# A change to a kernel

A Trainium2 kernel in Tile for eight cores. Each change is traced through the code before it is run; then its result is given, and at the end why.

## The inputs

From the reference program:

~~~python
kernel_name = 'mk_adaln_d1_jaxref_r8_846b46'
_drawn_inputs = setup_float32
def setup_float32(seed: int=0):
    np.random.seed(seed)
    _w = jnp.asarray
    def _L0_attn_setup():
        import jax, jax.numpy as jnp
        import numpy as np
        N_FILTERS = 128
        N_HEADS = 16
        key = jax.random.key(0)
        k1, k2, k3 = jax.random.split(key, 3)
        x = jax.random.normal(k1, (8, 128, N_FILTERS), dtype=jnp.float32)
        w_qkv = jax.random.normal(k2, (N_FILTERS, N_FILTERS * 3), dtype=jnp.float32) * (0.02 / N_FILTERS) ** 0.5
        w_out = jax.random.normal(k3, (N_FILTERS, N_FILTERS), dtype=jnp.float32) * (0.02 / N_FILTERS) ** 0.5
        return {'x': x, 'w_qkv': w_qkv, 'w_out': w_out}
    _L0_attn_in = _L0_attn_setup()
    def _L0_ffn_setup():
        import jax, jax.numpy as jnp
        import numpy as np
        TOP_K = 2
        EPS = 1e-20
        def _moe(x, w_router, w_gate, w_up, w_down):
            B, S, D = x.shape
            E = w_router.shape[1]
            xf = x.reshape(-1, D)
            T = xf.shape[0]
            scores = jax.nn.softmax(xf @ w_router, axis=-1)
            topk_w, topk_idx = jax.lax.top_k(scores, TOP_K)
            topk_w = topk_w / (jnp.sum(topk_w, axis=-1, keepdims=True) + EPS)
            comb = jnp.zeros((T, E), dtype=xf.dtype).at[jnp.arange(T)[:, None], topk_idx].set(topk_w)
            g = jnp.einsum('td,edh->eth', xf, w_gate)
            u = jnp.einsum('td,edh->eth', xf, w_up)
            h = jax.nn.silu(g) * u
            out_e = jnp.einsum('eth,ehd->etd', h, w_down)
            y = jnp.einsum('etd,te->td', out_e, comb)
            return y.reshape(B, S, D)
        key = jax.random.key(0)
        ks = jax.random.split(key, 5)
        B, S, D, E, H = (2, 256, 128, 8, 176)
        sd = 1.0 / np.sqrt(D)
        sh = 1.0 / np.sqrt(H)
        return {'x': jax.random.normal(ks[0], (B, S, D), dtype=jnp.float32), 'w_router': jax.random.normal(ks[1], (D, E), dtype=jnp.float32) * sd, 'w_gate': jax.random.normal(ks[2], (E, D, H), dtype=jnp.float32) * sd, 'w_up': jax.random.normal(ks[3], (E, D, H), dtype=jnp.float32) * sd, 'w_down': jax.random.normal(ks[4], (E, H, D), dtype=jnp.float32) * sh}
    _L0_ffn_in = _L0_ffn_setup()
    _L0_c = _w((lambda *s: np.random.randn(*s).astype(np.float32) * 0.05)(8, 128))
    _L0_wmod = _w((lambda *s: np.random.randn(*s).astype(np.float32) * 0.05)(128, 6 * 128) * 128 ** (-0.5))
    _d = {'L0_attn_x': _L0_attn_in['x'], 'L0_attn_w_qkv': _L0_attn_in['w_qkv'], 'L0_attn_w_out': _L0_attn_in['w_out'], 'L0_ffn_w_router': _L0_ffn_in['w_router'], 'L0_ffn_w_gate': _L0_ffn_in['w_gate'], 'L0_ffn_w_up': _L0_ffn_in['w_up'], 'L0_ffn_w_down': _L0_ffn_in['w_down'], 'L0_c': _L0_c, 'L0_wmod': _L0_wmod}
    _x0 = _d['L0_attn_x']
    _d['L0_attn_x'] = jax.random.normal(jax.random.fold_in(jax.random.key(0), 1), (8, 512, 128), dtype=_x0.dtype)
    del _x0
    return _d
def setup_float32(seed=0):
    import zlib
    import numpy as np
    out = dict(_drawn_inputs(seed))
    spreads = {}
    factors = {'L0_attn_w_qkv': 22.25, 'L0_attn_w_out': 22.821}
    for name, (base, spread) in spreads.items():
        noise = np.random.default_rng([zlib.crc32(name.encode()), seed]).standard_normal(out[name].shape)
        drawn = base * np.exp(spread * noise) if base else spread * noise
        out[name] = jnp.asarray(drawn.astype(out[name].dtype))
    for name, factor in factors.items():
        out[name] = (out[name] * factor).astype(out[name].dtype)
    return out
def setup_inputs():
    return {k: jnp.asarray(v).astype(jnp.bfloat16) for k, v in setup_float32(0).items()}
~~~

## The kernel

This version passes the check below.

~~~python
from contextlib import ExitStack
import concourse.bass as bass
from concourse import mybir
from concourse.kernels.custom_comms.operand import get_peer_info
from concourse.libnrt import PhysicalAddress, logical_to_physical_core_id
F32 = mybir.dt.float32
BF16 = mybir.dt.bfloat16
ACT = mybir.ActivationFunctionType
OP = mybir.AluOpType
PSUM = bass.MemoryType.PSUM
N = 512
D = 128
H = 16
E = 8
HID = 176
NJ = E * HID // 128
EPS = 1e-5
SCALE = 128.0 ** -0.5
LIMIT = (60.0 / SCALE) ** 2
def input_shard_spec():
    mesh = ("core_a", "core_b", "hbm")
    return {"L0_attn_x": (mesh, None, None), "L0_c": (mesh, None)}
def pieces():
    out = []
    for j in range(NJ):
        lo, hi = j * 128, (j + 1) * 128
        for e in range(lo // HID, (hi - 1) // HID + 1):
            a, b = max(lo, e * HID), min(hi, (e + 1) * HID)
            out.append((j, e, a - lo, b - lo, a - e * HID, b - e * HID))
    return out
CHUNKS = ((0, 0, 128), (1, 0, 128), (2, 0, 128), (3, 0, 128))
SHIPS = ((0, 3), (3, 4))
SPRIO = 4
SPREAD = 2
OTHER = {
    100, 104, 121, 158, 174, 175, 225, 232, 235, 236, 237, 244, 272, 288, 294, 295, 296,
}
ORDER = (
    0, 70, 2, 71, 4, 72, 1, 5, 7, 3, 73, 8, 10, 74, 6, 75, 11, 13, 77, 9, 78, 76, 14, 79, 16, 12, 80, 17, 19, 15,
    299, 81, 82, 20, 22, 83, 18, 105, 84, 23, 21, 113, 25, 125, 114, 106, 126, 85, 28, 115, 26, 127, 93, 107, 29,
    128, 24, 108, 94, 129, 109, 31, 130, 87, 131, 110, 34, 132, 116, 32, 133, 101, 27, 111, 95, 134, 35, 102, 300,
    96, 135, 37, 30, 136, 97, 38, 40, 137, 86, 103, 138, 36, 33, 88, 98, 104, 112, 43, 41, 89, 139, 119, 147, 90,
    44, 91, 99, 92, 140, 42, 46, 39, 120, 100, 148, 142, 45, 49, 47, 117, 179, 180, 149, 50, 181, 150, 52, 151,
    182, 118, 141, 183, 48, 163, 53, 55, 121, 155, 143, 184, 185, 51, 164, 152, 122, 58, 54, 56, 186, 156, 187,
    165, 153, 123, 124, 188, 166, 144, 59, 61, 154, 189, 157, 145, 62, 159, 190, 64, 167, 160, 191, 158, 192, 57,
    60, 168, 193, 67, 171, 65, 161, 169, 68, 162, 170, 146, 194, 66, 201, 206, 63, 172, 195, 202, 69, 203, 207,
    211, 239, 240, 204, 208, 196, 212, 241, 242, 205, 216, 209, 243, 197, 217, 210, 252, 245, 173, 213, 218, 244,
    246, 198, 253, 247, 214, 254, 248, 219, 174, 221, 215, 249, 256, 199, 226, 220, 222, 250, 257, 255, 200, 227,
    251, 175, 223, 228, 283, 267, 275, 258, 224, 176, 285, 229, 269, 225, 268, 277, 276, 287, 259, 177, 271, 270,
    231, 178, 230, 260, 261, 278, 279, 262, 232, 272, 233, 284, 273, 274, 280, 282, 281, 234, 263, 286, 235, 264,
    288, 291, 290, 289, 265, 236, 266, 237, 292, 238, 293, 301, 294, 295, 296, 297, 298, 302,
)
class Op:
    def __init__(self, eng, dur, deps, emit, prio, takes=False, shared=False, alt=None):
        self.alt = alt
        self.eng, self.dur, self.deps, self.emit, self.prio, self.takes = eng, dur, deps, emit, prio, takes
        self.shared = shared
        self.start = self.end = None
        self.freed_by = None
def kernel(tc, ins, outs):
    nc = tc.nc
    x_d, c_d = ins["L0_attn_x"], ins["L0_c"]
    out = outs[0]
    with ExitStack() as st:
        cp = st.enter_context(tc.tile_pool(name="const", bufs=1))
        wk = st.enter_context(tc.tile_pool(name="work", bufs=4))
        pp = st.enter_context(tc.tile_pool(name="probs", bufs=3))
        ps_s = st.enter_context(tc.tile_pool(name="ps_s", bufs=2, space=PSUM))
        ps_av = st.enter_context(tc.tile_pool(name="ps_av", bufs=1, space=PSUM))
        ps_m = st.enter_context(tc.tile_pool(name="ps_m", bufs=3, space=PSUM))
        xs = cp.tile([128, 4, D], BF16, name="xs")
        nc.sync.dma_start(out=xs[:], in_=x_d[0].rearrange("(p j) d -> p j d", p=128))
        cT = cp.tile([128, 1], BF16, name="cT")
        nc.scalar.dma_start(out=cT[:], in_=c_d[:, :].rearrange("o k -> k o"))
        wmod = cp.tile([128, 6 * D], BF16, name="wmod")
        nc.scalar.dma_start(out=wmod[:], in_=ins["L0_wmod"][:, :])
        wqkv = cp.tile([128, 3 * D], BF16, name="wqkv")
        nc.sync.dma_start(out=wqkv[:], in_=ins["L0_attn_w_qkv"][:, :])
        wo = cp.tile([128, D], BF16, name="wo")
        nc.sync.dma_start(out=wo[:], in_=ins["L0_attn_w_out"][:, :])
        wr = cp.tile([128, E], BF16, name="wr")
        nc.sync.dma_start(out=wr[:], in_=ins["L0_ffn_w_router"][:, :])
        wg = cp.tile([128, E, HID], BF16, name="wg")
        nc.sync.dma_start(out=wg[:], in_=ins["L0_ffn_w_gate"].rearrange("e d h -> d e h"))
        wu = cp.tile([128, E, HID], BF16, name="wu")
        nc.sync.dma_start(out=wu[:], in_=ins["L0_ffn_w_up"].rearrange("e d h -> d e h"))
        ET = mybir.EngineType
        st.enter_context(tc.manual_schedule(engines={ET.PE, ET.Activation, ET.DVE, ET.Pool}))
        junk = cp.tile([128, 512], BF16, name="junk")
        nc.vector.memset(junk[:], 0.0)
        ident = cp.tile([128, 128], BF16, name="ident")
        nc.gpsimd.memset(ident[:], 1.0)
        nc.gpsimd.affine_select(out=ident[:], in_=ident[:], pattern=[[-1, 128]], compare_op=OP.is_equal,
                                fill=0.0, base=0, channel_multiplier=1)
        nhalf = cp.tile([128, 4], F32, name="nhalf")
        nc.gpsimd.memset(nhalf[:], -0.5)
        mask = cp.tile([128, 8], F32, name="mask")
        nc.gpsimd.memset(mask[:], 1.0)
        nc.gpsimd.affine_select(out=mask[:], in_=mask[:], pattern=[[-8, 8]], compare_op=OP.is_ge,
                                fill=0.0, base=0, channel_multiplier=1)
        nc.gpsimd.affine_select(out=mask[:], in_=mask[:], pattern=[[8, 8]], compare_op=OP.is_ge,
                                fill=0.0, base=7, channel_multiplier=-1)
        ind = cp.tile([128, 8], F32, name="ind")
        nc.gpsimd.memset(ind[:], 1.0)
        nc.gpsimd.affine_select(out=ind[:], in_=ind[:], pattern=[[-1, 8]], compare_op=OP.is_equal,
                                fill=0.0, base=-64, channel_multiplier=1)
        blk = cp.tile([64, 32], BF16, name="blk")
        nc.gpsimd.memset(blk[:], 0.0)
        nc.gpsimd.tensor_copy(out=blk[:, 0:8], in_=mask[0:64, :])
        P = pieces()
        qT = cp.tile([128, 2, N], BF16, name="qT")
        nc.vector.memset(qT[64:128], 0.0)
        kT = cp.tile([128, 2, N], BF16, name="kT")
        nc.vector.memset(kT[64:128], 0.0)
        wd = cp.tile([128, len(P), D], BF16, name="wd")
        vt = cp.tile([128, 4, H, 9], BF16, name="vt")
        tc_ = cp.tile([128, 1], F32, name="tc_")
        nc.scalar.activation(out=tc_[:], in_=cT[:], func=ACT.Tanh, scale=0.5)
        ch = cp.tile([128, 1], F32, name="ch")
        nc.gpsimd.tensor_scalar(out=ch[:], in0=cT[:], scalar1=0.5, scalar2=None, op0=OP.mult)
        s1 = cp.tile([128, 128], BF16, name="s1")
        nc.scalar.activation(out=s1[:], in_=tc_[:].to_broadcast([128, 128]), func=ACT.Identity, scale=ch[:], bias=ch[:])
        warm = ps_s.tile([128, 512], F32, tag="s", name="warm")
        for i in range(7):
            nc.tensor.matmul(warm[:], lhsT=junk[:, 0:128], rhs=junk[:], start=True, stop=True)
        pmod = ps_m.tile([128, 512], F32, tag="m", name="pmod")
        for j in range(6):
            nc.tensor.matmul(pmod[:, j:j + 1], lhsT=wmod[:, j * D:(j + 1) * D], rhs=s1[:, 0:1], start=True, stop=True)
        for i, j in enumerate((2, 5)):
            nc.tensor.matmul(pmod[:, 128 * (i + 1):128 * (i + 2)], lhsT=s1[:], rhs=wmod[:, j * D:(j + 1) * D],
                             start=True, stop=True)
        for i in range(2):
            nc.tensor.matmul(warm[:], lhsT=junk[:, 0:128], rhs=junk[:], start=True, stop=True)
        st1 = cp.tile([128, 4, 6], F32, name="st1")
        mv1 = cp.tile([128, 4, 2], F32, name="mv1")
        ve1 = cp.tile([128, 4], F32, name="ve1")
        rs1 = cp.tile([128, 4], F32, name="rs1")
        for u in range(2):
            for t in (2 * u, 2 * u + 1):
                nc.vector.bn_stats(out=st1[:, t, :], in_=xs[:, t, :])
            for t in (2 * u, 2 * u + 1):
                nc.vector.bn_aggr(out=mv1[:, t, :], in_=st1[:, t, :])
            sl = slice(2 * u, 2 * u + 2)
            nc.vector.tensor_scalar(out=ve1[:, sl], in0=mv1[:, sl, 1], scalar1=EPS, scalar2=None, op0=OP.add)
            nc.gpsimd.tensor_tensor(out=rs1[:, sl], in0=ve1[:, sl], in1=nhalf[:, sl], op=OP.pow)
        xn = cp.tile([128, 4, D], BF16, name="xn1")
        ptr = [ps_m.tile([128, 256], BF16, tag="m", name="ptr") for _ in range(2)]
        modT = cp.tile([128, 6], F32, name="modT")
        m1 = cp.tile([128, 6], F32, name="m1")
        for t in range(4):
            if t == 2:
                nc.vector.tensor_copy(out=modT[:], in_=pmod[:, 0:6])
                nc.vector.tensor_scalar(out=m1[:], in0=modT[:], scalar1=1.0, scalar2=None, op0=OP.add)
            nc.vector.tensor_scalar(out=xn[:, t, :], in0=xs[:, t, :], scalar1=mv1[:, t, 0:1], scalar2=rs1[:, t:t + 1],
                                    op0=OP.subtract, op1=OP.mult)
            nc.tensor.transpose(ptr[t // 2][:, t % 2 * 128:(t % 2 + 1) * 128], xn[:, t, :], ident[:])
            for i in range((0, 2, 0, 3)[t]):
                nc.tensor.matmul(warm[:], lhsT=junk[:, 0:128], rhs=junk[:], start=True, stop=True)
        pm = cp.tile([128, 256], F32, name="pm")
        nc.scalar.copy(out=pm[:], in_=pmod[:, 128:384])
        hT = cp.tile([128, N], BF16, name="hT")
        nc.scalar.activation(out=hT[:, 0:256], in_=ptr[0][:], func=ACT.Identity, scale=m1[:, 1:2],
                             bias=modT[:, 0:1])
        nc.vector.tensor_scalar(out=hT[:, 256:512], in0=ptr[1][:], scalar1=m1[:, 1:2], scalar2=modT[:, 0:1],
                                op0=OP.mult, op1=OP.add)
        km = cp.tile([128, H, N], BF16, name="km")
        def mask_k(h):
            nc.vector.tensor_scalar(out=km[:, h, :], in0=kT[:, h // 8, :], scalar1=mask[:, h % 8:h % 8 + 1],
                                    scalar2=ind[:, h % 8:h % 8 + 1], op0=OP.mult, op1=OP.add)
        def project_qk(base, hf, name):
            t = ps_m.tile([128, 512], F32, tag="m", name=name)
            nc.tensor.matmul(t[0:64, :], lhsT=wqkv[:, base + hf * 64:base + (hf + 1) * 64], rhs=hT[:], start=True, stop=True)
            return t
        pk = project_qk(D, 0, "pk0")
        nc.vector.tensor_copy(out=kT[0:64, 0, :], in_=pk[0:64, :])
        pq = project_qk(0, 0, "pq0")
        nc.scalar.copy(out=qT[0:64, 0, :], in_=pq[0:64, :])
        for h in range(2):
            mask_k(h)
        pv = ps_m.tile([128, 512], F32, tag="m", name="pv")
        for t in range(4):
            nc.tensor.matmul(pv[:, t * 128:(t + 1) * 128], lhsT=hT[:, t * 128:(t + 1) * 128], rhs=wqkv[:, 2 * D:3 * D],
                             start=True, stop=True)
        nc.gpsimd.memset(vt[:, :, :, 8:9], 1.0)
        nc.gpsimd.memset(wd[:], 0.0)
        for i, (j, e, a, b, ha, hb) in enumerate(P):
            nc.sync.dma_start(out=wd[a:b, i, :], in_=ins["L0_ffn_w_down"][e, ha:hb, :])
        nc.scalar.copy(out=vt[:, :, :, 0:8], in_=pv[:].rearrange("p (t h e) -> p t h e", t=4, h=H))
        pk1 = project_qk(D, 1, "pk1")
        pq1 = project_qk(0, 1, "pq1")
        nc.scalar.copy(out=qT[0:64, 1, :], in_=pq1[0:64, :])
        C = 128
        HG = 2
        NG = H // HG
        NC = N // C
        wgf = wg[:].rearrange("p e h -> p (e h)")
        wuf = wu[:].rearrange("p e h -> p (e h)")
        gab = cp.tile([128, 256], F32, name="gab")
        sgn = cp.tile([128, 256], F32, name="sgn")
        wog = cp.tile([128, D], BF16, name="wog")
        gbh = cp.tile([128, 128], F32, name="gbh")
        wdg = cp.tile([128, len(P), D], BF16, name="wdg")
        sg, avs = {}, {}
        bank = ps_av.tile([128, 512], F32, name="bank")
        groups = [(ci, g) for ci, (_, _, n) in enumerate(CHUNKS) for g in range(H * n // 256)]
        def scores(G, s=None):
            ci, g = groups[G]
            tj, p0, n = CHUNKS[ci]
            hg = 256 // n
            if s is None:
                s = ps_s.tile([128, hg, 4, n], F32, tag="s", name="s")
            for i in range(hg):
                h = g * hg + i
                for kb in range(4):
                    nc.tensor.matmul(s[:, i, kb, :], lhsT=km[:, h, kb * 128:(kb + 1) * 128],
                                     rhs=qT[:, h // 8, tj * 128 + p0:tj * 128 + p0 + n], start=True, stop=True)
            sg[G] = s
        def probs(G, p=None):
            n = CHUNKS[groups[G][0]][2]
            p = p or pp.tile([128, 256 // n, 4, n], BF16, tag="p", name="p")
            nc.scalar.activation(out=p[:], in_=sg[G][:], func=ACT.Exp, scale=SCALE)
            sg[G] = p
        def values(G):
            ci, g = groups[G]
            n = CHUNKS[ci][2]
            hg = 256 // n
            if g == 0:
                avs[ci] = bank[0:n, 0:H * 9].rearrange("p (h e) -> p h e", h=H)
            for i in range(hg):
                h = g * hg + i
                for kb in range(4):
                    nc.tensor.matmul(avs[ci][:, h, :], lhsT=sg[G][:, i, kb, :], rhs=vt[:, kb, h, :],
                                     start=(kb == 0), stop=(kb == 3))
        sq = cp.tile([64, 2, 2, N], BF16, name="sq")
        safe = cp.tile([1, 1], mybir.dt.int32, name="safe")
        def square(i, hf):
            src = (qT, kT)[i]
            nc.gpsimd.tensor_tensor(out=sq[:, i, hf, :], in0=src[0:64, hf, :], in1=src[0:64, hf, :], op=OP.mult)
        def gates():
            nc.gpsimd.tensor_scalar(out=sgn[:], in0=pm[:], scalar1=0.0, scalar2=2.0, op0=OP.is_ge, op1=OP.mult)
            nc.gpsimd.tensor_scalar(out=sgn[:], in0=sgn[:], scalar1=-1.0, scalar2=None, op0=OP.add)
            nc.gpsimd.tensor_tensor(out=gab[:], in0=pm[:], in1=sgn[:], op=OP.mult)
            nc.gpsimd.tensor_scalar(out=gab[:], in0=gab[:], scalar1=0.25, scalar2=None, op0=OP.max)
            nc.gpsimd.tensor_tensor(out=gab[:], in0=gab[:], in1=sgn[:], op=OP.mult)
            nc.gpsimd.tensor_tensor(out=wog[:], in0=wo[:], in1=gab[:, 0:128], op=OP.mult)
            nc.gpsimd.tensor_scalar(out=gbh[:], in0=gab[:, 128:256], scalar1=0.5, scalar2=None, op0=OP.mult)
        def opening():
            mask_k(4)
            mask_k(5)
            square(1, 0)
            square(0, 0)
            square(0, 1)
            yield
            mask_k(6)
            mask_k(7)
            nc.vector.tensor_copy(out=kT[0:64, 1, :], in_=pk1[0:64, :])
            square(1, 1)
            yield
            mask_k(8)
            mask_k(9)
            gates()
            yield
            mask_k(10)
            mask_k(11)
            mask_k(12)
            mask_k(13)
            pn = ps_m.tile([128, N], F32, tag="m", name="pn")
            for i in range(2):
                for hf in range(2):
                    r = 32 * (2 * i + hf)
                    nc.tensor.matmul(pn[r:r + 32, :], lhsT=blk[:], rhs=sq[:, i, hf, :], start=True, stop=True)
            nrm = cp.tile([128, 1], BF16, name="nrm")
            nc.vector.tensor_reduce(out=nrm[:], in_=pn[:], axis=mybir.AxisListType.X, op=OP.max)
            yield
            mask_k(14)
            mask_k(15)
            pw = ps_m.tile([1, 128], F32, tag="m", name="pw")
            nc.tensor.matmul(pw[:], lhsT=nrm[:], rhs=ident[:], start=True, stop=True)
            row = cp.tile([1, 128], F32, name="row")
            nc.vector.tensor_copy(out=row[:], in_=pw[:])
            both = cp.tile([1, 64], F32, name="both")
            nc.vector.tensor_tensor(out=both[:], in0=row[:, 0:64], in1=row[:, 64:128], op=OP.mult)
            peak = cp.tile([1, 1], F32, name="peak")
            nc.vector.tensor_reduce(out=peak[:], in_=both[:], axis=mybir.AxisListType.X, op=OP.max)
            nc.vector.tensor_scalar(out=safe[:], in0=peak[:], scalar1=LIMIT, scalar2=None, op0=OP.is_le)
            yield
        neg = cp.tile([128, 2, 4, 128], BF16, name="neg")
        def with_row_max(flag, s1_):
            with tc.If(flag < 1):
                s0 = sg[NG]
                nc.vector.memset(neg[:], 0.0)
                for hf in range(2):
                    with tc.For_i(0, 8, 1) as j:
                        for qb in range(4):
                            full = (s0, s1_)[qb // 2][:].rearrange("p a b c -> p (a b c)")[:, (qb % 2) * N:(qb % 2 + 1) * N]
                            nc.tensor.matmul(full, lhsT=qT[:, hf, qb * 128:(qb + 1) * 128],
                                             rhs=km[:, bass.ds(j + 8 * hf, 1), :].rearrange("p a n -> p (a n)"),
                                             start=True, stop=True)
                            nc.vector.tensor_reduce(out=neg[:, hf, qb, bass.ds(j + 64, 1)], in_=full,
                                                    axis=mybir.AxisListType.X, op=OP.max)
                nc.vector.tensor_scalar(out=neg[:], in0=neg[:], scalar1=-1.0, scalar2=None, op0=OP.mult)
                for hf in range(2):
                    pt = ps_m.tile([128, N], BF16, tag="m", name="pt")
                    for qb in range(4):
                        nc.tensor.transpose(pt[:, qb * 128:(qb + 1) * 128], neg[:, hf, qb, :], ident[:])
                    nc.vector.tensor_copy(out=qT[64:128, hf, :], in_=pt[64:128, :])
                redo = cp.tile([128, HG, 4, C], BF16, name="redo")
                for hf in range(2):
                    with tc.For_i(0, 8 // HG, 1) as g:
                        for i in range(HG):
                            h = g * HG + (8 * hf + i)
                            for kb in range(4):
                                nc.tensor.matmul(
                                    s0[:, i, kb, :],
                                    lhsT=km[:, bass.ds(h, 1), kb * 128:(kb + 1) * 128].rearrange("p a n -> p (a n)"),
                                    rhs=qT[:, hf, 0:C], start=True, stop=True)
                        nc.scalar.activation(out=redo[:], in_=s0[:], func=ACT.Exp, scale=SCALE)
                        for i in range(HG):
                            h = g * HG + (8 * hf + i)
                            for kb in range(4):
                                nc.tensor.matmul(
                                    avs[0][:, bass.ds(h, 1), :].rearrange("p a n -> p (a n)"), lhsT=redo[:, i, kb, :],
                                    rhs=vt[:, kb, bass.ds(h, 1), :].rearrange("p a n -> p (a n)"),
                                    start=(kb == 0), stop=(kb == 3))
                for G in (NG - 2, NG - 1):
                    p = sg[G]
                    scores(G, s1_)
                    probs(G, p)
                scores(NG, s0)
        scores(0)
        mask_k(2)
        mask_k(3)
        scores(1)
        q = opening()
        for G in range(NG):
            probs(G)
            if G == NG - 2:
                flag = nc.values_load(safe[0:1, 0:1], min_val=0, max_val=1)
            next(q, None)
            if G == NG - 2:
                hot = ps_m.tile([128, 512], F32, tag="m", name="hot")
                nc.tensor.matmul(hot[:], lhsT=junk[:, 0:128], rhs=junk[:], start=True, stop=True)
            if G < NG - 1:
                scores(G + 2)
            if G < NG - 2:
                values(G)
        nc.tensor.matmul(hot[:], lhsT=junk[:, 0:128], rhs=junk[:], start=True, stop=True)
        spare = ps_s.tile([128, HG, 4, C], F32, tag="s", name="spare")
        with_row_max(flag, spare)
        values(NG - 2)
        scores(NG + 1, spare)
        values(NG - 1)
        na = sum(n == 128 for _, _, n in CHUNKS)
        recv = cp.tile([128, 8, na, D], BF16, name="recv")
        ysb = cp.tile([128, na, D], BF16, name="ysb")
        recv2 = cp.tile([64, 8, 2, D], BF16, name="recv2")
        ysb2 = cp.tile([64, 2, D], BF16, name="ysb2")
        ops, before, downs = [], {}, []
        def op(eng, dur, deps, emit, prio, takes=False, shared=False, alt=None):
            o = Op(eng, dur, deps, emit, prio, takes, shared, alt)
            ops.append(o)
            return o
        def finish(ci, av_done):
            tj, p0, C = CHUNKS[ci]
            T = {}
            w = C / 128
            def new(pool, shape, dt, name, **kw):
                T[name] = pool.tile(shape, dt, tag=name + str(C), name=name, **kw)
                return T[name]
            chain, late = ci * 0.01, 20 + ci
            prio = chain
            res = xs[:, tj, :]
            po, pa = bank[:, 144:208].bitcast(BF16), bank[0:C, 208:336]
            pt, pr = bank[:, 336:400].bitcast(BF16), bank[0:C, 400:408]
            def e_rl():
                new(wk, [C, H, 1], F32, "rl")
                nc.vector.reciprocal(out=T["rl"][:], in_=avs[ci][:, :, 8:9])
            def e_o():
                new(wk, [C, H, 8], BF16, "o")
                nc.vector.tensor_tensor(out=T["o"][:], in0=avs[ci][:, :, 0:8], in1=T["rl"][:].to_broadcast([C, H, 8]),
                                        op=OP.mult)
            def e_to():
                nc.tensor.transpose(po[:, 0:C], T["o"][:].rearrange("p h e -> p (h e)"), ident[0:C, 0:C])
            last = ci == len(CHUNKS) - 1
            def e_oT(eng):
                new(wk, [128, C], BF16, "oT")
                if eng == "ACT":
                    nc.scalar.copy(out=T["oT"][:], in_=po[:, 0:C])
                else:
                    nc.vector.tensor_copy(out=T["oT"][:], in_=po[:, 0:C])
            def e_pa():
                nc.tensor.matmul(pa, lhsT=ident[0:C, 0:C], rhs=res, start=True, stop=False)
                nc.tensor.matmul(pa, lhsT=T["oT"][:], rhs=wog[:], start=False, stop=True)
            def e_x1(eng):
                new(wk, [C, D], F32, "x1")
                if eng == "ACT":
                    nc.scalar.copy(out=T["x1"][:], in_=pa)
                else:
                    nc.vector.tensor_copy(out=T["x1"][:], in_=pa)
            def e_bn():
                new(wk, [C, 6], F32, "st2")
                nc.vector.bn_stats(out=T["st2"][:], in_=pa)
            def e_ag():
                new(wk, [C, 2], F32, "mv2")
                nc.vector.bn_aggr(out=T["mv2"][:], in_=T["st2"][:])
            def e_ve():
                new(wk, [C, 1], F32, "ve2")
                nc.vector.tensor_scalar(out=T["ve2"][:], in0=T["mv2"][:, 1:2], scalar1=EPS, scalar2=None, op0=OP.add)
            def e_rs():
                new(wk, [C, 1], F32, "rs2")
                nc.gpsimd.tensor_tensor(out=T["rs2"][:], in0=T["ve2"][:], in1=nhalf[0:C, 0:1], op=OP.pow)
            def e_xn():
                new(wk, [C, D], BF16, "xn2")
                nc.vector.tensor_scalar(out=T["xn2"][:], in0=T["x1"][:], scalar1=T["mv2"][:, 0:1], scalar2=T["rs2"][:],
                                        op0=OP.subtract, op1=OP.mult)
            def e_pt():
                nc.tensor.transpose(pt[:, 0:C], T["xn2"][:], ident[0:C, 0:C])
            def e_h2(eng):
                new(wk, [128, C], BF16, "h2")
                if eng == "ACT":
                    nc.scalar.activation(out=T["h2"][:], in_=pt[:, 0:C], func=ACT.Identity, scale=m1[:, 4:5],
                                         bias=modT[:, 3:4])
                    return
                nc.vector.tensor_scalar(out=T["h2"][:], in0=pt[:, 0:C], scalar1=m1[:, 4:5], scalar2=modT[:, 3:4],
                                        op0=OP.mult, op1=OP.add)
            def e_pr():
                nc.tensor.matmul(pr, lhsT=T["h2"][:], rhs=wr[:], start=True, stop=True)
            def e_lg(eng):
                new(wk, [C, E], F32, "lg")
                if eng == "ACT":
                    nc.scalar.copy(out=T["lg"][:], in_=pr)
                else:
                    nc.vector.tensor_copy(out=T["lg"][:], in_=pr)
            def e_top():
                new(wk, [C, 8], F32, "top")
                nc.vector.max(out=T["top"][:], in_=T["lg"][:])
            def e_nm():
                new(wk, [C, 1], F32, "nm")
                nc.vector.reduce_max(out=T["nm"][:], in_=T["lg"][:], axis=mybir.AxisListType.X, negate=True)
            def e_ex():
                new(wk, [C, E], F32, "ex")
                new(wk, [C, 1], F32, "z")
                nc.scalar.activation(out=T["ex"][:], in_=T["lg"][:], func=ACT.Exp, bias=T["nm"][:], accum_out=T["z"][:])
            def e_es():
                new(wk, [C, E], F32, "es")
                new(wk, [C, 1], F32, "s12")
                nc.vector.scalar_tensor_tensor(out=T["es"][:], in0=T["lg"][:], scalar=T["top"][:, 1:2], in1=T["ex"][:],
                                               op0=OP.is_ge, op1=OP.mult, accum_out=T["s12"][:])
            def e_sz():
                new(wk, [C, 1], F32, "sz")
                nc.vector.scalar_tensor_tensor(out=T["sz"][:], in0=T["z"][:], scalar=1e-20, in1=T["s12"][:],
                                               op0=OP.mult, op1=OP.add)
            def e_rc():
                nc.vector.reciprocal(out=T["sz"][:], in_=T["sz"][:])
            def e_cb():
                new(wk, [C, E], F32, "cb")
                nc.vector.tensor_scalar(out=T["cb"][:], in0=T["es"][:], scalar1=T["sz"][:], scalar2=None, op0=OP.mult)
            d = av_done
            freed = dict(before)
            for eng, dur, fn in (("DVE", 0.165, e_rl), ("DVE", 0.2, e_o), ("PE", 0.07, e_to),
                                 ("DVE", 0.135, e_oT), ("PE", 0.14, e_pa)):
                d = op(eng, dur, (d if fn is e_rl else [d]) + freed.get(fn.__name__, []), fn, prio, shared=True,
                       alt=("ACT", 0.16) if fn is e_oT else None)
                if fn is e_oT:
                    before["e_to"] = [d]
            pa_ = d
            waits = [pa_]
            x1 = op("DVE", 0.2, [pa_], e_x1, prio + 0.002, shared=True, alt=("ACT", 0.16))
            for eng, dur, fn in (("DVE", 0.2, e_bn), ("DVE", 0.075, e_ag),
                                 ("DVE", 0.07, e_ve), ("POOL", 0.51, e_rs), ("DVE", 0.32, e_xn), ("PE", 0.07, e_pt),
                                 ("DVE", 0.255, e_h2)):
                d = op(eng, dur, [d] + ([x1] if fn is e_xn else freed.get(fn.__name__, [])), fn, prio, shared=fn not in (e_ag, e_ve, e_rs, e_xn),
                       alt=("ACT", 0.345) if fn is e_h2 else None)
                waits.append(d)
                if fn is e_bn:
                    before["e_pa"] = [x1, d]
                if fn is e_h2:
                    before["e_pt"] = [d]
            h2 = d
            def e_warm():
                if "gB" not in T:
                    T["gA"], T["gB"] = (ps_s.tile([128, B, C], F32, tag="s", name=k) for k in ("gA", "gB"))
                for i in range(4):
                    nc.tensor.matmul(T["gB"][:, i, :], lhsT=junk[:, 0:128], rhs=junk[:, 0:C], start=True, stop=True)
            def e_stay():
                nc.tensor.matmul(bank[:], lhsT=junk[:, 0:128], rhs=junk[:], start=True, stop=True)
            warms = []
            if last:
                warms = [op("PE", 0.264, [d, exped[len(groups) - 1]], e_warm, 50) for d in waits[:6]]
            pr_ = op("PE", 0.03, [h2] + freed.get("e_pr", []), e_pr, prio, shared=True)
            lg = op("DVE", 0.07, [pr_], e_lg, prio, shared=True, alt=("ACT", 0.1))
            before["e_pr"] = [lg]
            nm = op("DVE", 0.075, [lg], e_nm, 0.9)
            top = op("DVE", 0.075, [lg], e_top, 0.91)
            d = op("ACT", 0.245, [nm], e_ex, 0.9)
            cbd = op("DVE", 0.14, [d, top], e_es, 0.9)
            sz = op("DVE", 0.07, [cbd], e_sz, 0.95)
            rinv = op("DVE", 0.075, [sz], e_rc, 0.95)
            cb = op("DVE", 0.133, [rinv], e_cb, 0.95)
            dst = ysb[:, ci, :] if C == 128 else ysb2[:, int(p0 > 0), :]
            cols = 256 // C
            spans = [(j0, min(2 * cols if last else cols, NJ - j0)) for j0 in range(0, NJ, 2 * cols if last else cols)]
            B = 2 * cols if last else cols
            def e_gu(j0, n, which):
                def f():
                    if last:
                        if which == 0 and j0 < 2 * B:
                            T["g", j0] = T["gB" if j0 else "gA"][:]
                        else:
                            T["gu"[which], j0] = ps_m.tile([128, B, C], F32, tag="m", name="gu1")[:]
                    elif which == 0:
                        gu = ps_m.tile([128, 2, B, C], F32, tag="m", name="gu")
                        T["g", j0], T["u", j0] = gu[:, 0], gu[:, 1]
                    for i in range(n):
                        j = j0 + i
                        nc.tensor.matmul(T["gu"[which], j0][:, i, :], lhsT=(wgf, wuf)[which][:, j * 128:(j + 1) * 128],
                                         rhs=T["h2"][:], start=True, stop=True)
                return f
            def e_th(j0, n):
                def f():
                    tg = T["tg", j0] = wk.tile([128, B, C], F32, tag="tg%d" % last, name="tg", bufs=6)
                    nc.scalar.activation(out=tg[:, 0:n], in_=T["g", j0][:, 0:n], func=ACT.Tanh, scale=0.5)
                return f
            def e_hg(j0, n):
                def f():
                    hg = T["hg", j0] = wk.tile([128, B, C], BF16, tag="hg%d" % last, name="hg", bufs=6)
                    nc.vector.scalar_tensor_tensor(out=hg[:, 0:n], in0=T["tg", j0][:, 0:n], scalar=1.0,
                                                   in1=T["g", j0][:, 0:n], op0=OP.add, op1=OP.mult)
                return f
            def e_us(j0, n):
                def f():
                    us = wk.tile([128, B, C], BF16, tag="us%d" % last, name="us", bufs=6)
                    nc.scalar.copy(out=us[:, 0:n], in_=T["u", j0][:, 0:n])
                    T["u", j0] = us[:]
                return f
            def e_hh(j0, n):
                def f(eng):
                    if "hh" not in T:
                        new(wk, [128, NJ, C], BF16, "hh")
                    eng = nc.gpsimd if eng == "POOL" else nc.vector
                    eng.tensor_tensor(out=T["hh"][:, j0:j0 + n], in0=T["hg", j0][:, 0:n], in1=T["u", j0][:, 0:n],
                                      op=OP.mult)
                return f
            hhs, hgs, stays = {}, [], []
            spread = ci == SPREAD
            gw = 0.066 * w
            for j0, n in spans:
                if last:
                    g = op("PE", n * gw, [h2, exped[len(groups) - 1]] + warms, e_gu(j0, n, 0), 3 + j0 * 0.01,
                           takes=j0 >= 2 * B)
                    u = op("PE", n * gw, [h2], e_gu(j0, n, 1), 3.01 + j0 * 0.01, takes=True)
                else:
                    g = u = op("PE", 2 * n * gw, [h2], lambda j0=j0, n=n: (e_gu(j0, n, 0)(), e_gu(j0, n, 1)()), late,
                                takes=True)
                th = op("ACT", 0.05 + n * C / 1200, [g], e_th(j0, n), 1 + j0 * 0.01)
                us = u
                if last or spread:
                    us = op("ACT", 0.05 + n * C / 1200, [u, th], e_us(j0, n), 1.01 + j0 * 0.01)
                hg = op("DVE", 0.07 + n * C / 960, [us if spread else th], e_hg(j0, n), late + j0 * 0.01)
                if spread:
                    hh = op("POOL", 0.1 + n * C / 490, [hg, us], e_hh(j0, n), late - 0.25 + j0 * 0.01,
                            alt=("DVE", 0.07 + n * C / 1900))
                else:
                    hh = op("DVE", 0.07 + n * C / (1900 if last else 960), [hg, us], e_hh(j0, n), late - 0.25 + j0 * 0.01,
                            alt=("POOL", 0.1 + n * C / 490) if last else ("DVE", 0.07 + n * C / 960))
                if last:
                    u.freed_by = us
                    if j0 >= 2 * B:
                        g.freed_by = hg
                    hgs.append(hg)
                    stays += [op("PE", 0.263, [lg, d], e_stay, 50, shared=True) for d in (th, hg)]
                else:
                    g.freed_by = hg if spread else hh
                for j in range(j0, j0 + n):
                    hhs[j] = hh
            def e_py(half):
                def f():
                    pool, tag = (ps_s, "s") if last else (ps_m, "m")
                    py = pool.tile([128, 512], F32, tag=tag, name="py")[:]
                    T["py", half] = py
                    for e in range(4 * half, 4 * half + 4):
                        mine = [i for i, q in enumerate(P) if q[1] == e]
                        for i in mine:
                            nc.tensor.matmul(py[0:C, (e % 4) * D:(e % 4 + 1) * D], lhsT=T["hh"][:, P[i][0], :],
                                             rhs=wdg[:, i, :], start=(i == mine[0]), stop=(i == mine[-1]))
                return f
            def e_prod(half):
                def f(eng):
                    if "prod" not in T:
                        T["prod"] = wk.tile([C, E, D], BF16, tag="prod", name="prod", bufs=4)
                    py = T["py", half][0:C].rearrange("p (e d) -> p e d", e=4)
                    es = slice(4 * half, 4 * half + 4)
                    if eng == "DVE":
                        nc.vector.tensor_tensor(out=T["prod"][:, es, :], in0=py,
                                                in1=T["cb"][:, es].unsqueeze(2).to_broadcast([C, 4, D]), op=OP.mult)
                    else:
                        for i in range(4):
                            e = 4 * half + i
                            nc.scalar.activation(out=T["prod"][:, e, :], in_=py[:, i, :], func=ACT.Copy,
                                                 scale=T["cb"][:, e:e + 1])
                return f
            def e_fold(k):
                def f(eng):
                    t = T["prod"]
                    (nc.gpsimd if eng == "POOL" else nc.vector).tensor_tensor(
                        out=t[:, 0:k, :], in0=t[:, 0:k, :], in1=t[:, k:2 * k, :], op=OP.add)
                return f
            def e_sum(eng):
                if last:
                    new(wk, [C, D], F32, "acc")
                (nc.gpsimd if eng == "POOL" else nc.vector).tensor_tensor(
                    out=T["acc"][:] if last else dst, in0=T["prod"][:, 0, :], in1=T["x1"][:], op=OP.add)
            def e_mix():
                new(wk, [C, D], F32, "odd")
                for e in range(4, 8):
                    src = T["py", 1][0:C, (e - 4) * D:(e - 3) * D]
                    acc = T["odd" if e % 2 else "acc"][:]
                    if e == 5:
                        nc.vector.tensor_scalar(out=acc, in0=src, scalar1=T["cb"][:, 5:6], scalar2=None, op0=OP.mult)
                    else:
                        nc.vector.scalar_tensor_tensor(out=acc, in0=src, scalar=T["cb"][:, e:e + 1], in1=acc,
                                                       op0=OP.mult, op1=OP.add)
            def e_y():
                nc.vector.tensor_tensor(out=dst, in0=T["acc"][:], in1=T["odd"][:], op=OP.add)
            prods = []
            for half in range(2):
                need = list({id(hhs[q[0]]): hhs[q[0]] for q in P if q[1] // 4 == half}.values())
                py = op("PE", 9 * 0.066, need + hgs[half:half + 1] + stays[0:4], e_py(half), late - 0.3, takes=not last)
                if last and half:
                    py.deps += stays + downs[-1:]
                downs.append(py)
                if last and half == 1:
                    break
                d = op("DVE", 0.61, [py, cb], e_prod(half), late - 0.4, alt=("ACT", 1.0))
                py.freed_by = d
                prods.append(d)
            for k in (2, 1) if last else (4, 2, 1):
                d = op("POOL", 0.1 + k * 0.27, [d] + prods, e_fold(k), late - 0.4, alt=("DVE", 0.07 + k * 0.067))
            d = op("POOL", 0.38, [d, x1], e_sum, late - 0.4, alt=("DVE", 0.2))
            if not last:
                return d
            d = op("DVE", 1.05, [py, cb, d], e_mix, late - 0.4)
            py.freed_by = d
            return op("DVE", 0.2, [d], e_y, late - 0.4)
        def e_wdg():
            nc.gpsimd.tensor_tensor(out=wdg[:], in0=wd[:], in1=gbh[:].unsqueeze(1).to_broadcast([128, len(P), D]), op=OP.mult)
        cc = []
        def open_collective():
            nc.gpsimd.memset(recv[:], 0.0)
            if na < 4:
                nc.gpsimd.memset(recv2[:], 0.0)
            cc.append(st.enter_context(tc.collective(replica_groups=[list(range(8))], shared_outs=[recv[:], recv2[:]],
                                                     sems=4)))
        def ship(k, dst, src, first):
            def f():
                sem = cc[0].sems[k]
                for arm in tc.SwitchCoreId([ET.Pool], n=128):
                    rank = arm.logical % 8
                    root = PhysicalAddress.from_phys(
                        logical_to_physical_core_id(arm.logical - rank, arm.node_id_4), node_id=arm.node_id_4)
                    if rank:
                        peer = get_peer_info(arm.pa, root)
                        cc[0].remote_dma(dst[:, rank], src, remote_sem=sem, pid=peer.peer_pid,
                                         routing_id=peer.peer_routing_id, dma_engine_mask=peer.peer_dma_mask)
                    else:
                        if first:
                            cc[0].wait_entry_barrier(synchronizes=[])
                        inc = 0
                        for r in range(1, 8):
                            peer = PhysicalAddress.from_phys(
                                logical_to_physical_core_id(arm.logical + r, arm.node_id_4), node_id=arm.node_id_4)
                            inc += bin(get_peer_info(peer, root).peer_dma_mask).count("1")
                        cc[0].wait_inc(sem, inc, acquire=[dst[:, 1:8]])
            return f
        def store(dst, mine, theirs):
            nc.sync.dma_start(out=dst[:, 0], in_=mine)
            nc.sync.dma_start(out=dst[:, 1:8], in_=theirs)
        full = out[:, :, :].rearrange("r (p j) d -> p r j d", p=128)
        av_done = {}
        scored, exped, valued = {}, {}, {}
        none = Op("ACT", 0, [], None, 0)
        none.end = 0.0
        for G in range(NG, len(groups)):
            ci, g = groups[G]
            n = CHUNKS[ci][2]
            if G >= NG + 2:
                scored[G] = op("PE", 0.53, [exped[G - 2]], lambda G=G: scores(G), SPRIO + G * 0.001)
            deps = [scored[G]] if G in scored else [none]
            if G - 3 in valued:
                deps.append(valued[G - 3])
            exped[G] = op("ACT", 0.904, deps, lambda G=G: probs(G), 10 + G * 0.001)
            valued[G] = op("PE", 0.18 if n == 128 else 0.42, [exped[G]], lambda G=G: values(G), 5 + G * 0.001, shared=True)
            av_done.setdefault(ci, []).append(valued[G])
        av_done[0] = [op("PE", 0.9, [], lambda: None, -1)]
        ys = []
        for ci in range(len(CHUNKS)):
            first_op = len(ops)
            ys.append(finish(ci, av_done[ci]))
            read = ops[first_op + 1]
            for G in range(NG, len(groups)):
                if groups[G][0] == ci + 1:
                    valued[G].deps.append(read)
        pows = [o for o in ops if o.eng == "POOL" and o.prio < 1]
        wdg_op = op("POOL", 4.6, [pows[0]], e_wdg, 1.5)
        for o in downs:
            o.deps.append(wdg_op)
        opened = op("POOL", 4.0, [pows[1], wdg_op], open_collective, 50)
        shipped = [opened]
        for k, (ci, cj) in enumerate(SHIPS):
            if CHUNKS[ci][2] == 128:
                dst, src, mine = recv[:, :, ci:cj, :], ysb[:, ci:cj, :], ysb[:, ci:cj, :]
                o_dst = full[:, :, ci:cj, :]
            else:
                i = int(CHUNKS[ci][1] > 0)
                dst, src, mine = recv2[:, :, i, :], ysb2[:, i, :], ysb2[:, i, :]
                o_dst = full[64 * i:64 * i + 64, :, 3, :]
            def f(k=k, dst=dst, src=src, mine=mine, o_dst=o_dst):
                ship(k, dst, src, k == 0)()
                store(o_dst, mine, dst[:, 1:8])
            shipped.append(op("POOL", 1.2, [shipped[-1], ys[cj - 1]], f, 60))
        for i in ORDER:
            o = ops[i]
            if o.alt:
                o.emit(o.alt[0] if i in OTHER else o.eng)
            else:
                o.emit()
~~~

## The check

Each version is built for the chip and then run in the instruction-level simulator with its race detector on. The run must end, and the outputs must be finite and agree with the reference within bounds. A version can fail by a data race, a semaphore race, a deadlock, NaN or inf, wrong values, a read of memory that it has not written, or a refusal by the build. The simulator fills memory that was never written with NaN and refuses most reads of bytes that still belong to an earlier tile. Tile gives a tile its slot at its first write; tiles of one tag take their slots in the order in which the code first writes them, while other ready work may be reordered; a deadlock over slots is found when the kernel is built. The race detector takes semaphore waits and drains, with what follows from them, as order. Queue order serves between TensorE's matmuls and transposes, except in the row-tile case below; on another engine it does not order a compute instruction's write after an earlier compute instruction's read, whatever the distance. It also counts as data races, when nothing orders them, two engines on one PSUM bank and 32-partition quadrant, reads included; two matmuls from different row tiles of one tiling mode into one bank and quadrant; and two Pool instructions in which different Q7 cores both read or both write the same 16 partitions, the cores being counted from each operand's start partition. A wait on an engine's compute instruction covers its earlier compute instructions. Most reads of SBUF or PSUM bytes last written under another tensor's name are refused, padding included.

## Change 1, to the kernel above

~~~diff
--- before.py
+++ after.py
@@ -29,26 +29,26 @@
             out.append((j, e, a - lo, b - lo, a - e * HID, b - e * HID))
     return out
 CHUNKS = ((0, 0, 128), (1, 0, 128), (2, 0, 128), (3, 0, 128))
-SHIPS = ((0, 3), (3, 4))
+SHIPS = ((0, 2), (2, 4))
 SPRIO = 4
 SPREAD = 2
 OTHER = {
-    100, 104, 121, 158, 174, 175, 225, 232, 235, 236, 237, 244, 272, 288, 294, 295, 296,
+    108, 112, 116, 154, 230, 232, 234, 235, 236, 237, 244, 280, 288, 294, 295, 296,
 }
 ORDER = (
-    0, 70, 2, 71, 4, 72, 1, 5, 7, 3, 73, 8, 10, 74, 6, 75, 11, 13, 77, 9, 78, 76, 14, 79, 16, 12, 80, 17, 19, 15,
-    299, 81, 82, 20, 22, 83, 18, 105, 84, 23, 21, 113, 25, 125, 114, 106, 126, 85, 28, 115, 26, 127, 93, 107, 29,
-    128, 24, 108, 94, 129, 109, 31, 130, 87, 131, 110, 34, 132, 116, 32, 133, 101, 27, 111, 95, 134, 35, 102, 300,
-    96, 135, 37, 30, 136, 97, 38, 40, 137, 86, 103, 138, 36, 33, 88, 98, 104, 112, 43, 41, 89, 139, 119, 147, 90,
-    44, 91, 99, 92, 140, 42, 46, 39, 120, 100, 148, 142, 45, 49, 47, 117, 179, 180, 149, 50, 181, 150, 52, 151,
-    182, 118, 141, 183, 48, 163, 53, 55, 121, 155, 143, 184, 185, 51, 164, 152, 122, 58, 54, 56, 186, 156, 187,
-    165, 153, 123, 124, 188, 166, 144, 59, 61, 154, 189, 157, 145, 62, 159, 190, 64, 167, 160, 191, 158, 192, 57,
-    60, 168, 193, 67, 171, 65, 161, 169, 68, 162, 170, 146, 194, 66, 201, 206, 63, 172, 195, 202, 69, 203, 207,
-    211, 239, 240, 204, 208, 196, 212, 241, 242, 205, 216, 209, 243, 197, 217, 210, 252, 245, 173, 213, 218, 244,
-    246, 198, 253, 247, 214, 254, 248, 219, 174, 221, 215, 249, 256, 199, 226, 220, 222, 250, 257, 255, 200, 227,
-    251, 175, 223, 228, 283, 267, 275, 258, 224, 176, 285, 229, 269, 225, 268, 277, 276, 287, 259, 177, 271, 270,
-    231, 178, 230, 260, 261, 278, 279, 262, 232, 272, 233, 284, 273, 274, 280, 282, 281, 234, 263, 286, 235, 264,
-    288, 291, 290, 289, 265, 236, 266, 237, 292, 238, 293, 301, 294, 295, 296, 297, 298, 302,
+    0, 70, 2, 71, 4, 72, 1, 5, 7, 73, 3, 8, 74, 10, 75, 6, 11, 76, 77, 13, 9, 14, 78, 16, 12, 79, 80, 17, 299, 81,
+    19, 15, 82, 20, 22, 83, 18, 101, 23, 21, 25, 109, 102, 125, 126, 84, 26, 127, 28, 103, 110, 128, 104, 129, 97,
+    29, 130, 131, 85, 105, 31, 24, 106, 98, 132, 133, 111, 86, 87, 134, 34, 27, 30, 32, 107, 112, 300, 135, 108,
+    99, 35, 88, 93, 136, 37, 94, 137, 100, 38, 40, 113, 36, 33, 138, 151, 95, 114, 96, 41, 139, 43, 117, 152, 141,
+    115, 140, 89, 116, 44, 142, 90, 163, 39, 91, 46, 42, 92, 153, 164, 154, 118, 49, 45, 47, 119, 165, 147, 50,
+    166, 179, 52, 180, 120, 148, 48, 181, 155, 55, 53, 121, 182, 51, 149, 156, 183, 159, 150, 56, 185, 184, 167,
+    58, 54, 122, 160, 168, 186, 157, 187, 143, 59, 57, 61, 158, 188, 123, 161, 169, 171, 62, 162, 189, 170, 144,
+    124, 64, 190, 60, 65, 145, 191, 67, 146, 192, 173, 221, 172, 68, 193, 63, 66, 174, 222, 69, 201, 223, 175, 226,
+    239, 202, 240, 224, 194, 241, 203, 242, 196, 227, 204, 243, 206, 176, 245, 211, 228, 207, 246, 253, 177, 212,
+    244, 247, 229, 195, 248, 255, 178, 205, 216, 254, 252, 213, 208, 197, 249, 214, 198, 217, 250, 257, 256, 218,
+    251, 215, 225, 219, 199, 209, 275, 267, 258, 277, 269, 259, 276, 210, 268, 260, 261, 279, 281, 284, 278, 262,
+    271, 273, 270, 282, 280, 283, 220, 263, 230, 274, 285, 272, 231, 264, 287, 286, 265, 291, 288, 290, 289, 301,
+    266, 200, 292, 232, 293, 233, 294, 295, 296, 297, 234, 298, 302, 235, 236, 237, 238,
 )
 class Op:
     def __init__(self, eng, dur, deps, emit, prio, takes=False, shared=False, alt=None):
~~~

### Trace

1. Hunks, in order.
- `SHIPS` goes from `((0, 3), (3, 4))` to `((0, 2), (2, 4))`. It changes the slices of `recv`, `ysb` and `out` moved under `cc[0].sems[0]` and `sems[1]`, and the index in `ys[cj - 1]`.
- `OTHER` changes which ops take their `alt` engine.
- `ORDER` re-lists the emission of all ops. It touches the first-write order of tags `m`, `tg0`, `hg0`, `us0`, `tg1`, `hg1` and `us1`, the PSUM `bank`, and the place of the two ships.

2. Numbering of `ops`. `CHUNKS` gives 32 groups, with `NG = 8`.
- G=8 and G=9 add two ops each (0 to 3). G=10..31 add three each, so G=10 is 4,5,6 and G=31 is 67,68,69. Op 70 is `av_done[0]`.
- `finish(0)` is 71..124: 22 ops to `cb` at 92, six spans of four at 93..116, then 117 `py0`, 118 `prod0`, 119 `py1`, 120 `prod1`, 121..123 folds, 124 `e_sum`.
- `finish(1)` is 125..178, with `e_sum` at 178.
- `finish(2)` has spans of five: 179..200, 201..230, 231 `py0`, 232 `prod0`, 233 `py1`, 234 `prod1`, 235..237 folds, 238 `e_sum`.
- `finish(3)` is 239..298: six warms at 252..257, spans of eight at 267..290, 291 `py0`, 293 `py1`, 297 `e_mix`, 298 `e_y`.
- 299 is `e_wdg`, 300 the collective, 301 and 302 the ships. The total is 303, which agrees with the largest index in `ORDER`.

3. `OTHER`: does each moved op have an alternative, and is it legal?
- 108, 112 and 116 are `hh` of chunk 0 (alt "DVE", so no engine change). 154 is `hh` of chunk 1, likewise.
- 230 is `hh` of the spread chunk, moved from Pool to DVE. Its inputs are `hg` and `us`, both SBUF.
- 232 and 234 are `prod` on ACT, reading PSUM with `scale=T["cb"]`, which ACT may do.
- 235, 236 and 237 are folds on DVE, with SBUF operands.
- 280 and 288 are `hh` of the last chunk on Pool, where `u` has become the SBUF tile `us`.
- No Pool op receives a PSUM operand. This closes on `T["u", j0] = us[:]`.

4. Tag `m` has three slots. Could the new first-write order jam?
- The takes start 101, 109, 97, 105, 93, 113, 151, 117, 163.
- 105 needs 101's slot; 104, its last reader, is emitted before 105. 93 needs 109's, and 112 precedes it. 113 needs 105's, and 108 precedes it. 151 needs 97's, and 100 precedes it. 117 needs 93's, and 96 precedes it. 163 needs 113's, and 116 precedes it.
- Middle: 119 needs 151's slot, and 154 comes earlier. 147 needs 117's, and 118 comes earlier. 171 needs 155's, and 158 comes earlier.
- Spread chunk: 221 needs 167's slot, and 170 comes earlier. 201 needs 171's, and 172 comes earlier. 206 needs 221's, and 224 comes earlier. 216 needs 226's, and 229 comes earlier.
- No cycle appears in these trips.

5. Tags `hg0` and `tg0` have six slots, shared by chunks 0 to 2, and chunk 0 now starts with its third span. Allocation order within the tag is by emission. Every chunk-0 `hh` precedes the chunk-1 `hg` of the same span (96 before 149, 116 before 169), and every chunk-1 `hh` precedes its chunk-2 counterpart (150 before 204, 170 before 229). No blocked slot shows up.

6. `bank` columns: is `values` of the next chunk still kept after the readers? `read = ops[first_op + 1]` is 72, 126, 180. Op 1 (`values(8)`) comes after 72, 109 and the other chunk-1 value ops precede nothing in `bank` columns 0..143 except through `rl`/`o`. Correction: 109 is a gate/up op of chunk 0, not a value op. The chunk-1 value ops are 1, 3, 6, ..., 21, and 125 (`rl`) follows 21. This closes on the printed order "23, 21, 25, 109, 102, 125".

7. Ship 0: `src = ysb[:, 0:2, :]`. The writers are 124 and 178. The order has 124 and 178 well before 301, and 300, which memsets `recv` and opens the collective, is also earlier. The slice is fully written before it is read.

8. Ship 1: `dst, src, mine = recv[:, :, 2:4, :], ysb[:, 2:4, :], ysb[:, 2:4, :]`. Which ops write the source?
- `ysb[:, 3, :]` is written by `e_y`, op 298: `nc.vector.tensor_tensor(out=dst, in0=T["acc"][:], ...)`.
- `ysb[:, 2, :]` is written only by `e_sum` of chunk 2, op 238, through `out=T["acc"][:] if last else dst` with `dst = ysb[:, ci, :]`.
- The ship's dependency list is `[shipped[-1], ys[cj - 1]]`. With cj = 4 this names `ys[3]` alone. Nothing names `ys[2]`.
- Before the change, `(0, 3)` named `ys[2]`, and the ship holding chunk 3 held only chunk 3.

9. Does the printed order still put 238 before 302? The tail reads "293, 233, 294, 295, 296, 297, 234, 298, 302, 235, 236, 237, 238". So 302 is emitted before folds 235..237 and before the sum at 238. The last loop emits strictly by `for i in ORDER`, and `deps` is never consulted there.

10. Might another write fill `ysb[:, 2, :]` earlier? `ysb = cp.tile([128, na, D], ...)` has no memset; `open_collective` clears only `recv` (and `recv2` when `na < 4`). Slices 0, 1 and 3 are written by 124, 178 and 298. No printed line writes slice 2 before 302.

11. Could the scheduler place 238 first all the same? Dependencies are found from accesses in the order traced. Ship 1 reads slice 2 first and 238 writes it later, so the edge is write-after-read: 238 must wait for the read. `manual_schedule` also lists PE, ACT, DVE and Pool. The wrong order is therefore fixed rather than a matter of timing.

12. Effect: on ranks 1..7, `cc[0].remote_dma(dst[:, rank], src, ...)` reads 128 elements per partition that were never written; on every core, `store` has `nc.sync.dma_start(out=dst[:, 0], in_=mine)` reading the same slice. The simulator holds NaN there. If the read itself were let through, NaN would reach `out`, column block j = 2. The semaphore count is unaffected, since `inc` depends only on the peers' DMA masks, so no hang comes first.

13. Weighing. Slots, engines, `bank` and ship 0 close. Ship 1 reads `ysb[:, 2, :]` ahead of its only writer on every schedule. Forecast: the first failure is a read of memory never written; NaN in the output is the same fault seen one step later.

Verdict before the run: it reads memory that it has not written, or goes out of bounds (chance of passing: 3 in 100).

### Result

The version read memory that it had not written, or went out of bounds.

~~~text
concourse.bass_interp.WorkerFailure: Worker process crashed during simulation: 4 (exit code 1), 5 (exit code 1), 6 (exit code 1), 7 (exit code 1)
Worker 4 raised RuntimeError: Attempt to read data for sbuf tensor ysb_638 (id: 59) accessed memory that's partially uninitialized
(The other workers' errors are in this exception's `raised`, and on stderr.)
~~~

## Trying a fix

Steps 8 to 11 found it: `ysb_638` is `ysb`, and its slice 2 is still unwritten because the new `ORDER` puts 302 before 235 to 238. A repair must emit 238 before 302; the ship's dependency list should also name every chunk it carries.

~~~diff
--- before.py
+++ after.py
@@ -49,5 +49,5 @@
     251, 215, 225, 219, 199, 209, 275, 267, 258, 277, 269, 259, 276, 210, 268, 260, 261, 279, 281, 284, 278, 262,
     271, 273, 270, 282, 280, 283, 220, 263, 230, 274, 285, 272, 231, 264, 287, 286, 265, 291, 288, 290, 289, 301,
-    266, 200, 292, 232, 293, 233, 294, 295, 296, 297, 234, 298, 302, 235, 236, 237, 238,
+    266, 200, 292, 232, 293, 233, 294, 295, 296, 297, 234, 235, 236, 237, 238, 298, 302,
 )
 class Op:
@@ -718,5 +718,5 @@
                 ship(k, dst, src, k == 0)()
                 store(o_dst, mine, dst[:, 1:8])
-            shipped.append(op("POOL", 1.2, [shipped[-1], ys[cj - 1]], f, 60))
+            shipped.append(op("POOL", 1.2, [shipped[-1]] + ys[ci:cj], f, 60))
         for i in ORDER:
             o = ops[i]
~~~

Both products, 232 and 234, precede folds 235 to 237, and 238 then fills `ysb[:, 2, :]` before 302 reads it. All 303 indices remain, each once, and the dependency edit creates no op. The moved ops take no new PSUM or `prod` slot. New is Pool op 238 between ships 301 and 302, on bytes that ship 0 leaves alone. The remaining risk is a fault elsewhere in the long reordered list that the crash hid. Chance of passing: 90 in 100.

The patched version passed the check.

The run confirms that the patched version passes, though it was not run on a chip. The patch cures the fault: 238 now writes `ysb[:, 2, :]` before 302 reads it, and both `SHIPS` pairs stay as changed. It also puts the DVE folds 235 to 237 before 298 on that engine, which that need does not ask for. What it gives up is emitting ship 1 ahead of the folds 235 to 237 and the sum 238. The `ys[ci:cj]` edit was not tested alone, and the last loop emits without it.

## Why change 1 failed

The rule that decides the case is the check's: a version can fail by a read of memory that it has not written. The last loop emits strictly by `ORDER`, so an entry in `deps` adds no wait and a missing one removes none, and Tile can order a read only after writes already traced. Before the change, `(0, 3)` made `cj - 1` name chunk 2, and that `ORDER` put 124, 178 and 238 before 301. On a chip, by the code, stale bytes would be sent and stored in place of chunk 2's result (not run).

The trace in hindsight. The forecast was right. Step 8 found the missing producer by listing the writers of `ysb[:, 2:4, :]`; steps 9 and 10 decided it, with the emission tail and the absence of any other writer of slice 2. These steps hold, and the claim in step 6 about 109 was corrected within that step.

The failing result did not say which of the two readers in step 12 was met first. A deadlock over slots is found at the build, and that version reached the simulation, so the slot conclusions of steps 4 and 5 were already borne out. The patched version passed with the same `OTHER` and the same order but for the tail, which supports the conclusions of steps 3, 6 and 7 too.

To carry over. When a change regroups slices of a buffer into different sends under a fixed emission order, list the writer of every slice in each send and check that each stands before that send in the order, not only the last slice's writer.
